# A change to a kernel

A Trainium2 kernel in raw Bass. Each change is traced through the code before it is run; then its result is given, and at the end why.

## The inputs

From the reference program:

~~~python
kernel_name = 'mk_conv_seq_d2_conv_nchw512_5059f5'
~~~

The reference program's inputs, by name, type and shape:

~~~text
x: float32 [8, 512, 128, 128]
L0_conv_w_down: float32 [256, 2, 3, 3]
L0_conv_w_conv: float32 [8, 2]
L0_conv_w_up: float32 [512]
L1_conv_bias: float32 [512]
L1_conv_up_filter: float32 [12]
L1_conv_down_filter: float32 [12]
~~~

## The kernel

This version passes the check below. Parts that the changes do not touch are left out, as marked.

~~~python
from contextlib import ExitStack
import numpy as np
import concourse.bass as bass
from concourse import mybir
ALU = mybir.AluOpType
ACT = mybir.ActivationFunctionType
AX = mybir.AxisListType
F32 = mybir.dt.float32
F32R = mybir.dt.float32r
P = 128
B, CH, H, W = 8, 512, 128, 128
C = CH // 2
CB = C // P
HO, WO = H // 2, W // 2
PX = HO * WO
TAPS = 2 * 3 * 3
K, N = 8, 2
KM_ITERS, EM_ITERS = 10, 10
EPS = 1e-6
FT = 12
UH, UW = 2 * H, 2 * W
SLOPE, GAIN = 0.2, 2.0 ** 0.5
QR = 16
NQ = HO // QR
IN_ROWS = 2 * QR + 1
V_ROWS = 10
T_ROWS = QR - V_ROWS
GR = P // B
G_PX = PX // GR
UNITS = B * CH // 2
GROUPS = UNITS // 2
def constants():
# ... lines 33 to 41 left out
    parts["before"] = np.broadcast_to((np.arange(K)[None] < np.arange(K)[:, None]).astype(np.float32), (P, K, K)).reshape(P, -1)
    s = np.linspace(0.0, HO - 1.0, H).astype(np.float32)
    i0 = np.floor(s).astype(np.int64)
    i1 = np.minimum(i0 + 1, HO - 1)
    f = (s - i0).astype(np.float32)
    lin = np.zeros((HO, H), np.float32)
    lin[i0, np.arange(H)] += np.float32(1) - f
    lin[i1, np.arange(H)] += f
    parts["lin"] = np.concatenate([lin, np.zeros((P - HO, H), np.float32)])
    pair = np.zeros((P, 2 * W), np.float32)
    pair[:WO, :W] = lin
    pair[WO:, W:] = lin
    parts["lin_pair"] = pair
    t = np.arange(FT)[None, :, None]
# ... lines 56 to 60 left out
    at, n = {}, 0
    for name, a in parts.items():
        at[name] = (n, n + a.shape[1])
        n += a.shape[1]
    return np.ascontiguousarray(np.concatenate(list(parts.values()), axis=1)), at
def build(nc, x, w_down, w_conv, w_up, bias, up_filter, down_filter, consts, out):
    at = constants()[1]
    ctx = ExitStack()
    with ctx:
        def sb(name, shape, dt=F32):
            return ctx.enter_context(nc.sbuf_tensor(name, shape, dt))
        def sem(name):
            return ctx.enter_context(nc.semaphore(name))
        conv_dram = nc.dram_tensor("conv_dram", (B * C, PX), F32, kind="Internal").ap()
        mean_dram = nc.dram_tensor("mean_dram", (B, K, PX), F32, kind="Internal").ap()
        bank = [ctx.enter_context(nc.psum_tensor(f"bank{i}", [P, 512], F32)) for i in range(8)]
# ... lines 77 to 90 left out
        wc_all = sb("wc_all", [P, K, N])
        def const(name):
            a, b = at[name]
            return cst[:, a:b]
        ident = const("ident")
        number = const("number")
        small_loaded = sem("small_loaded")
        taps_loaded = sem("taps_loaded")
        ready = sem("ready")
        def convolution():
            with ExitStack() as own:
                def sb(name, shape, dt=F32):
                    return own.enter_context(nc.sbuf_tensor(name, shape, dt))
                def sem(name):
                    return own.enter_context(nc.semaphore(name))
# ... lines 106 to 108 left out
                rows_in = [sb(f"rows_in{i}", [P, 2, IN_ROWS, W]) for i in range(2)]
                conv = [sb(f"conv{i}", [P, QR, WO]) for i in range(2)]
                in_loaded = [sem(f"in_loaded{i}") for i in range(2)]
                conv_stored = [sem(f"conv_stored{i}") for i in range(2)]
# ... lines 113 to 117 left out
                UB = CB * NQ
                order = [(i, kh, kw) for i in range(2) for kh in (1, 0, 2) for kw in (1, 0, 2)]
                def conv_in(n, i, kh, kw, r0, r1):
                    c0 = (1, 0, 1)[kw]
                    return rows_in[n % 2][:, i, 2 * r0 + kh:2 * (r1 - 1) + kh + 1:2, c0:c0 + 2 * (63 if kw == 0 else 64) - 1:2]
                block = own.enter_context(nc.Block())
                @block.sync
                def _(sp):
                    sp.dma_start(cst[:], consts[:, 0:n_small]).then_inc(small_loaded, 16)
                    with nc.allow_non_contiguous_dma(reason="a few small weights"):
                        sp.dma_start(tap_w[:], w_down.rearrange("(b c) i h w -> c b (i h w)", b=CB)).then_inc(small_loaded, 16)
                    sp.dma_start(up_f[:], up_filter.rearrange("(o t) -> o t", o=1).to_broadcast([P, FT])).then_inc(small_loaded, 16)
                    sp.dma_start(down_f[:], down_filter.rearrange("(o t) -> o t", o=1).to_broadcast([P, FT])).then_inc(small_loaded, 16)
                    sp.dma_start(w_up_all[:], w_up.rearrange("(o t) -> o t", o=1).to_broadcast([P, CH])).then_inc(small_loaded, 16)
                    sp.dma_start(wc_all[:].rearrange("p k n -> p (k n)"), w_conv.rearrange("k n -> (k n)").rearrange("(o t) -> o t", o=1).to_broadcast([P, K * N])).then_inc(small_loaded, 16)
                    for b in range(B):
                        sp.dma_start(bias_all[:, b * CH:(b + 1) * CH], bias.rearrange("(o t) -> o t", o=1).to_broadcast([P, CH])).then_inc(small_loaded, 16)
                    sp.dma_start(taps[:], consts[:, n_small:n_small + 2 * FT * UH]).then_inc(taps_loaded, 16)
                    def load(b, n, wait):
                        cb, q = n // NQ, n % NQ
                        if wait is not None:
                            sp.wait_ge(v_done, wait)
                            sp.wait_ge(t_done, wait)
                        lo = 1 if q == 0 else 0
                        src = x[bass.ds(b, 1)] if not isinstance(b, int) else x[b:b + 1]
                        src = src.rearrange("o (b c i) h w -> (o b) c i h w", b=CB, i=2)[cb]
                        sp.dma_start(rows_in[n % 2][:, :, lo:, :],
                                     src[:, :, 2 * QR * q - 1 + lo:2 * QR * (q + 1), :]).then_inc(in_loaded[n % 2], 16)
                    for n in range(UB):
                        load(0, n, n - 1 if n >= 2 else None)
                    with sp.Fori(1, B) as b:
                        for n in range(UB):
                            load(b, n, UB * b + n - 1)
                @block.vector
                def _(v):
                    v.memset(ones[:], 1.0).then_inc(ready, 1)
                    v.wait_ge(small_loaded, 16 * (6 + B))
                    v.tensor_tensor(diag[:], ident[:, None, :].to_broadcast([P, CB * TAPS, P]),
                                    tap_w[:].rearrange("p b t -> p (b t)")[:, :, None].to_broadcast([P, CB * TAPS, P]),
                                    ALU.mult).then_inc(diag_ready, 1)
                    v.wait_ge(taps_loaded, 16)
                    v.tensor_scalar(up_f[:], up_f[:], 2.0, None, ALU.mult).then_inc(ready, 1)
                    v.wait_ge(ready, 2)
                    n = 2
                    for t in range(FT):
                        for mat, f, k in ((up_t[:], up_f, 0), (down_t[:].rearrange("p j o -> p (j o)"), down_f, 1)):
                            where = taps[:, (k * FT + t) * UH:(k * FT + t + 1) * UH]
                            if t == 0:
                                v.tensor_scalar(mat, where, f[:, t:t + 1], None, ALU.mult).then_inc(ready, 1)
                            else:
                                v.wait_ge(ready, n - 1)
                                v.scalar_tensor_tensor(out=mat, in0=where, scalar=f[:, t:t + 1], in1=mat,
                                                       op0=ALU.mult, op1=ALU.add).then_inc(ready, 1)
                            n += 1
                    v.wait_ge(ready, n)
                    for full, high in ((up_t, up_h), (down_t, down_h)):
                        v.tensor_copy(high[:], full[:]).then_inc(ready, 1)
                    v.wait_ge(ready, n + 2)
                    for full, high, rest in ((up_t, up_h, up_l), (down_t, down_h, down_l)):
                        v.tensor_tensor(rest[:], full[:], high[:].bitcast(F32), ALU.subtract).then_inc(ready, 1)
                    def unit(b, n, first):
                        cb, q = n // NQ, n % NQ
                        v.wait_ge(in_loaded[n % 2], 16 * (n // 2 + 1) if first else (16 * (UB // 2)) * b + 16 * (n // 2 + 1))
                        if not (first and n < 2):
                            v.wait_ge(conv_stored[n % 2], 16 * (n // 2) if first else (16 * (UB // 2)) * b + 16 * (n // 2))
                        for s, (i, kh, kw) in enumerate(order):
                            r0 = 1 if (q == 0 and kh == 0) else 0
                            dst = conv[n % 2][:, r0:V_ROWS, (1 if kw == 0 else 0):]
                            w = tap_w[:, cb, (i * 3 + kh) * 3 + kw:(i * 3 + kh) * 3 + kw + 1]
                            src = conv_in(n, i, kh, kw, r0, V_ROWS)
                            last = s == TAPS - 1
                            if s == 0:
                                ins = v.tensor_scalar(dst, src, w, None, ALU.mult)
                            else:
                                v.wait_ge(vec_step, (TAPS - 1) * n + s if first else (TAPS - 1) * UB * b + ((TAPS - 1) * n + s))
                                ins = v.scalar_tensor_tensor(out=dst, in0=src, scalar=w, in1=dst, op0=ALU.mult, op1=ALU.add)
                            ins.then_inc(v_done if last else vec_step, 1)
                    for n in range(UB):
                        unit(0, n, True)
                    with v.Fori(1, B) as b:
                        for n in range(UB):
                            unit(b, n, False)
                @block.tensor
                def _(pe):
                    pe.wait_ge(diag_ready, 1)
                    def unit(b, n, first):
                        cb = n // NQ
                        pe.wait_ge(in_loaded[n % 2], 16 * (n // 2 + 1) if first else (16 * (UB // 2)) * b + 16 * (n // 2 + 1))
                        if not (first and n < 2):
                            pe.wait_ge(t_copied, n - 1 if first else UB * b + (n - 1))
                        acc = bank[n % 2][:, 0:T_ROWS * WO].rearrange("p (r w) -> p r w", r=T_ROWS)
                        for s, (i, kh, kw) in enumerate(order):
                            mm = pe.matmul(acc[:, :, (1 if kw == 0 else 0):],
                                           diag[:, cb * TAPS + (i * 3 + kh) * 3 + kw, :],
                                           conv_in(n, i, kh, kw, V_ROWS, QR), start=(s == 0), stop=(s == TAPS - 1),
                                           skip_group_check=True)
                        mm.then_inc(t_done, 1)
                    for n in range(UB):
                        unit(0, n, True)
                    with pe.Fori(1, B) as b:
                        for n in range(UB):
                            unit(b, n, False)
                @block.scalar
                def _(act):
                    def unit(b, n, first):
                        cb, q = n // NQ, n % NQ
                        act.wait_ge(t_done, n + 1 if first else UB * b + (n + 1))
                        if not (first and n < 2):
                            act.wait_ge(conv_stored[n % 2], 16 * (n // 2) if first else (16 * (UB // 2)) * b + 16 * (n // 2))
                        nc.scalar.activation(conv[n % 2][:, V_ROWS:, :].rearrange("p r w -> p (r w)"),
                                             bank[n % 2][:, 0:T_ROWS * WO], ACT.Copy).then_inc(t_copied, 1)
                        act.wait_ge(t_copied, n + 1 if first else UB * b + (n + 1))
                        act.wait_ge(v_done, n + 1 if first else UB * b + (n + 1))
                        rows = conv_dram[cb * P:(cb + 1) * P] if first else conv_dram[bass.ds(C * b + cb * P, P)]
                        act.dma_start(rows[:, q * QR * WO:(q + 1) * QR * WO],
                                      conv[n % 2][:].rearrange("p r w -> p (r w)")).then_inc(conv_stored[n % 2], 16)
                    for n in range(UB):
                        unit(0, n, True)
                    with act.Fori(1, B) as b:
                        for n in range(UB):
                            unit(b, n, False)
                    for i in range(2):
                        act.wait_ge(conv_stored[i], 16 * B * UB // 2)
        def clusters(soh, sohn):
            with ExitStack() as own:
                def sb(name, shape, dt=F32):
                    return own.enter_context(nc.sbuf_tensor(name, shape, dt))
                def sem(name):
                    return own.enter_context(nc.semaphore(name))
                NB = PX // P
# ... lines 248 to 273 left out
                same = sb("same", [P, K, K])
# ... lines 275 to 298 left out
                ITERS = KM_ITERS + 1
                STEPS = 11
                block = own.enter_context(nc.Block())
                @block.sync
                def _(sp):
                    for cb in range(CB):
                        sp.dma_start(xx[:, cb, :], conv_dram[cb * P:(cb + 1) * P]).then_inc(xx_loaded, 16)
                @block.vector
                def _(v):
                    n = 0
                    def chain(ins):
                        nonlocal n
                        n += 1
                        ins.then_inc(step, 1)
                        v.wait_ge(step, n)
# ... lines 314 to 321 left out
                    for cb in range(CB):
                        v.tensor_scalar(xs[:, cb, :], xx[:, cb, :], mn[:, cb:cb + 1], rng[:, cb:cb + 1],
                                        ALU.subtract, ALU.mult).then_inc(xs_ready, 1)
                    v.tensor_copy(wgt[:].rearrange("p b k -> p (b k)"), const("first_points")).then_inc(w_ready, 1)
                    for i in range(CB):
                        v.wait_ge(gram_mm, i + 1)
# ... lines 328 to 337 left out
                        def chain_r(ins):
                            nonlocal m
                            m += 1
                            ins.then_inc(step, 1)
                            v.wait_ge(step, r * STEPS + (base + m))
# ... lines 343 to 383 left out
                    chain(v.tensor_tensor(same[:], v_j, v_k, ALU.is_equal))
                    chain(v.tensor_tensor(same[:], same[:], const("before").rearrange("p (k j) -> p k j", k=K), ALU.mult))
                    chain(v.tensor_tensor(less[:], less[:], same[:], ALU.add))
                    chain(v.tensor_reduce(rank[:], less[:], AX.X, ALU.add))
# ... lines 388 to 397 left out
                def _(pe):
                    for t in range(NB * CB // 4):
                        cb, b0 = t % CB, 4 * (t // CB)
                        pe.wait_ge(xs_ready, cb + 1)
                        if t >= 4:
                            pe.wait_ge(tr_copied, t - 3)
                        for j in range(4):
                            mm = pe.transpose(bank[4 + t % 4][:, j * P:(j + 1) * P], xs[:, cb, (b0 + j) * P:(b0 + j + 1) * P], ident)
                        mm.then_inc(tr_ready, 1)
                    pe.wait_ge(tr_copied, NB * CB // 4)
                    for i in range(CB):
                        for t in range(NB):
                            mm = pe.matmul(bank[i][:, 0:C], xs_t[:, t, i * P:(i + 1) * P], xs_t[:, t, :],
                                           start=(t == 0), stop=(t == NB - 1))
                        mm.then_inc(gram_mm, 1)
                    pe.wait_ge(ready, 1)
                    with pe.Fori(0, ITERS) as r:
                        pe.wait_ge(w_ready, r + 2)
                        for i in range(CB):
                            for j in range(CB):
                                mm = pe.matmul(bank[2][:, i * K:(i + 1) * K], gram[:, j, i * P:(i + 1) * P], wgt[:, j, :],
                                               start=(j == 0), stop=(j == CB - 1))
                        mm.then_inc(xc_ready, 1)
                        pe.wait_ge(wx_ready, r + 1)
                        for j in range(CB):
                            mm = pe.matmul(bank[3][:, 0:K], ones[:], wx[:, j, :], start=(j == 0), stop=(j == CB - 1))
                        mm.then_inc(c2_ready, 1)
                        pe.wait_ge(oh_ready, r + 1)
                        for j in range(CB):
                            mm = pe.matmul(bank[4][:, 0:K], ones[:], oh[:, j, :], start=(j == 0), stop=(j == CB - 1))
                        mm.then_inc(cnt_ready, 1)
                    pe.wait_ge(w_ready, ITERS + 2)
                    for t in range(8):
                        if t >= 2:
                            pe.wait_ge(cl_copied, t - 1)
                        for j in range(CB):
                            mm = pe.matmul(bank[t % 2][0:K, :], ohn[:, j, :], xx[:, j, t * 512:(t + 1) * 512],
                                           start=(j == 0), stop=(j == CB - 1))
                        mm.then_inc(cl_mm, 1)
                    pe.wait_ge(sd_ready, 1)
                    pe.matmul(bank[5][:, 0:K], ones[0:K, :], spread_d[:], start=True, stop=True).then_inc(sp_bcast, 1)
                    pe.wait_ge(soh_ready, 1)
                    for j in range(CB):
                        mm = pe.matmul(bank[6][:, 0:K], ones[:], soh[:, j, :], start=(j == 0), stop=(j == CB - 1))
                    mm.then_inc(scnt_ready, 1)
                @block.scalar
                def _(act):
                    for t in range(NB * CB // 4):
                        cb, b0 = t % CB, 4 * (t // CB)
                        act.wait_ge(tr_ready, t + 1)
                        nc.scalar.activation(xs_t[:, b0:b0 + 4, cb * P:(cb + 1) * P],
                                             bank[4 + t % 4][:].rearrange("p (t c) -> p t c", t=4), ACT.Copy).then_inc(tr_copied, 1)
                    for t in range(8):
                        act.wait_ge(cl_mm, t + 1)
                        nc.scalar.activation(cl[:, t * 512:(t + 1) * 512], bank[t % 2][0:K, :], ACT.Copy).then_inc(cl_copied, 1)
                    act.wait_ge(cl_mean, 1)
                    nc.scalar.activation(xs[0:K, 0, :], cl[:], ACT.Square, bias=cl_neg[:, 0:1],
                                         accum_out=spread[:, 0:1]).then_inc(cl_spread, 1)
        def cluster_means(sohn):
            with ExitStack() as own:
                def sb(name, shape, dt=F32):
                    return own.enter_context(nc.sbuf_tensor(name, shape, dt))
                def sem(name):
                    return own.enter_context(nc.semaphore(name))
# ... lines 462 to 467 left out
                T = PX // 512
                block = own.enter_context(nc.Block())
                @block.sync
                def _(sp):
                    for b in range(B):
                        if b >= 2:
                            sp.wait_ge(cm_mm, T * (b - 1))
                        sp.dma_start(xb[b % 2][:], conv_dram[b * C:(b + 1) * C].rearrange("(j c) p -> c j p", j=CB)).then_inc(xb_loaded[b % 2], 16)
                @block.tensor
                def _(pe):
                    for b in range(B):
                        pe.wait_ge(xb_loaded[b % 2], 16 * (b // 2 + 1))
                        for t in range(T):
                            u = b * T + t
                            if u >= 4:
                                pe.wait_ge(cm_copied, u - 3)
                            for j in range(CB):
                                mm = pe.matmul(bank[u % 4][0:K, :], sohn[:, j, :], xb[b % 2][:, j, t * 512:(t + 1) * 512],
                                               start=(j == 0), stop=(j == CB - 1))
                            mm.then_inc(cm_mm, 1)
                @block.scalar
                def _(act):
                    for b in range(B):
                        if b >= 2:
                            act.wait_ge(cm_stored[b % 2], 16 * (b // 2))
                        for t in range(T):
                            u = b * T + t
                            act.wait_ge(cm_mm, u + 1)
                            nc.scalar.activation(cm[b % 2][:, t * 512:(t + 1) * 512], bank[u % 4][0:K, :], ACT.Copy).then_inc(cm_copied, 1)
                        act.wait_ge(cm_copied, T * (b + 1))
                        act.dma_start(mean_dram[b], cm[b % 2][:]).then_inc(cm_stored[b % 2], 16)
                    for i in range(2):
                        act.wait_ge(cm_stored[i], 16 * B // 2)
        def mixture(soh):
            with ExitStack() as own:
                def sb(name, shape, dt=F32):
                    return own.enter_context(nc.sbuf_tensor(name, shape, dt))
                def sem(name):
                    return own.enter_context(nc.semaphore(name))
                NK = N * K
                data = sb("data", [P, K, G_PX])
# ... lines 509 to 555 left out
                @block.sync
                def _(sp):
                    for b in range(B):
                        sp.dma_start(data[b * GR:(b + 1) * GR], mean_dram[b].rearrange("k (g p) -> g k p", g=GR)).then_inc(data_loaded, 16)
                @block.vector
                def _(v):
                    n = 0
                    def chain(ins, wait=True):
                        nonlocal n
                        n += 1
                        ins.then_inc(step, 1)
                        if wait:
                            v.wait_ge(step, n)
# ... lines 569 to 584 left out
                    PER = 1 + (NK - N) + 3 + N + 4 + 8
                    with v.Fori(0, EM_ITERS) as r:
                        m = 0
                        def chain_r(ins, wait=True):
                            nonlocal m
                            m += 1
                            ins.then_inc(step, 1)
                            if wait:
                                v.wait_ge(step, r * PER + (base + m))
                        chain_r(v.reciprocal(ivar[:], var[:]))
                        for k in range(K):
                            for i in range(N):
                                v.wait_ge(squared, r * NK + (k * N + i + 1))
                                src = sq[:, i * K + k, :]
                                s = ivar[:, i * K + k:i * K + k + 1]
                                if k == 0:
                                    v.tensor_scalar(maha[:, i, :], src, s, None, ALU.mult).then_inc(sq_used, 1)
                                else:
                                    v.wait_ge(sq_used if k == 1 else step, r * N + (i + 1) if k == 1 else r * PER + (base + 1 + (k - 2) * N + i + 1))
                                    chain_r(v.scalar_tensor_tensor(out=maha[:, i, :], in0=src, scalar=s, in1=maha[:, i, :],
                                                                   op0=ALU.mult, op1=ALU.add), False)
                        v.wait_ge(logs, 2 * r + 2)
                        chain_r(v.tensor_reduce(off[:], lvar[:].rearrange("p (n k) -> p n k", n=N), AX.X, ALU.add))
                        chain_r(v.tensor_scalar(off[:], off[:], float(K * np.log(2 * np.pi)), -0.5, ALU.add, ALU.mult))
                        chain_r(v.tensor_tensor(off[:], off[:], lwts[:], ALU.add))
                        for i in range(N):
                            chain_r(v.tensor_scalar(maha[:, i, :], maha[:, i, :], -0.5, off[:, i:i + 1], ALU.mult, ALU.add), i == N - 1)
                        chain_r(v.tensor_tensor(top[:], maha[:, 0, :], maha[:, 1, :], ALU.max))
                        v.tensor_tensor(maha[:], maha[:], top[:, None, :].to_broadcast([P, N, G_PX]), ALU.subtract).then_inc(shifted, 1)
                        v.wait_ge(expd, r + 1)
                        chain_r(v.tensor_tensor(top[:], resp[:, 0, :], resp[:, 1, :], ALU.add))
                        chain_r(v.reciprocal(top[:], top[:]))
                        chain_r(v.tensor_tensor(resp[:], resp[:], top[:, None, :].to_broadcast([P, N, G_PX]), ALU.mult))
                        for i in range(N):
                            for src, o in ((data, 0), (data2, NK)):
                                for k in range(K):
                                    v.tensor_tensor_reduce(out=scrap[:, k + K * (i if o == 0 else 1 - i), :],
                                                           in0=src[:, k, :], in1=resp[:, i, :], scale=1.0, scalar=0.0,
                                                           op0=ALU.mult, op1=ALU.add, accum_out=sums[:, o + i * K + k:o + i * K + k + 1]).then_inc(partial, 1)
                                v.wait_ge(partial, r * (4 * K + 1) + (2 * i + (o > 0) + 1) * K)
                        v.tensor_reduce(sums[:, 2 * NK:], resp[:], AX.X, ALU.add).then_inc(partial, 1)
                        v.wait_ge(total, r + 1)
                        chain_r(v.tensor_copy(tot[:], bank[3][:, 0:2 * NK + N]))
                        chain_r(v.reciprocal(inv_nk[:], tot[:, 2 * NK:]))
                        nk = inv_nk[:, :, None].to_broadcast([P, N, K])
                        chain_r(v.tensor_tensor(mu[:].rearrange("p (n k) -> p n k", n=N), tot[:, 0:NK].rearrange("p (n k) -> p n k", n=N), nk, ALU.mult), False)
                        chain_r(v.tensor_tensor(var[:].rearrange("p (n k) -> p n k", n=N), tot[:, NK:2 * NK].rearrange("p (n k) -> p n k", n=N), nk, ALU.mult))
                        chain_r(v.tensor_tensor(mu2[:], mu[:], mu[:], ALU.mult))
                        chain_r(v.tensor_tensor(var[:], var[:], mu2[:], ALU.subtract))
                        chain_r(v.tensor_scalar(var[:], var[:], EPS, EPS, ALU.add, ALU.max), False)
                        chain_r(v.tensor_scalar(wts[:], tot[:, 2 * NK:], 1.0 / PX, None, ALU.mult))
                        v.tensor_scalar(mu_neg[:], mu[:], -1.0, None, ALU.mult).then_inc(params, 1)
                        assert m == PER, (m, PER)
                    n = base + EM_ITERS * PER
                    v.wait_ge(params, EM_ITERS + 1)
                    chain(v.tensor_tensor(swap[:], var[:, 0:K], var[:, K:NK], ALU.is_gt), False)
                    chain(v.tensor_tensor(swd[:], mu[:, K:NK], mu[:, 0:K], ALU.subtract))
                    chain(v.tensor_copy(box[:, 0, :], mu[:, 0:K]), False)
                    chain(v.tensor_copy(box[:, 1, :], mu[:, K:NK]))
                    swi = swap[:].bitcast(mybir.dt.uint32)
                    chain(v.copy_predicated(box[:, 0, :], swi, mu[:, K:NK]), False)
                    chain(v.copy_predicated(box[:, 1, :], swi, mu[:, 0:K]))
                    chain(v.tensor_tensor(box[:], box[:], wc_all[:].rearrange("p k n -> p n k"), ALU.mult))
                    v.tensor_tensor(z[:], box[:, 0, :], box[:, 1, :], ALU.add).then_inc(z_ready, 1)
                    v.wait_ge(e_ready, 1)
                    chain(v.tensor_scalar(y[:], y[:], 1.0, None, ALU.add))
                    v.reciprocal(y[:], y[:]).then_inc(y_ready, 1)
                    v.wait_ge(yt_mm, 1)
                    chain(v.tensor_copy(y_t[:], bank[4][0:K, 0:P]), False)
                    chain(v.tensor_copy(soh_t[:], bank[5][0:K, 0:C]))
                    v.tensor_copy(y_b[:], y_t[:, 0:P:GR][:, :, None].to_broadcast([K, B, P])).then_inc(yb_ready, 1)
                    for b in range(B):
                        v.wait_ge(gate_mm, b + 1)
                        v.scalar_tensor_tensor(out=coef[:, b * CH:(b + 1) * CH].rearrange("p (c i) -> p c i", i=2),
                                               in0=bank[b % 2][:, 0:C, None].to_broadcast([P, C, 2]), scalar=1.0,
                                               in1=w_up_all[:].rearrange("p (c i) -> p c i", i=2),
                                               op0=ALU.add, op1=ALU.mult).then_inc(gate_used, 1)
                    v.wait_ge(gate_used, B)
                @block.tensor
                def _(pe):
                    pe.wait_ge(data_loaded, 16 * B)
                    pe.matmul(bank[0][:, 0:K], const("first_of_batch"), data[:, :, 0], start=True, stop=True)
                    pe.matmul(bank[0][:, K:NK], const("last_of_batch"), data[:, :, G_PX - 1], start=True, stop=True)
                    pe.wait_ge(moments, 1)
                    pe.matmul(bank[1][:, 0:K], const("same_batch"), sums[:, 0:K], start=True, stop=True).then_inc(moments_mm, 1)
                    pe.wait_ge(moments, 2)
                    pe.matmul(bank[2][:, 0:K], const("same_batch"), sums[:, K:2 * K], start=True, stop=True).then_inc(moments_mm, 1)
                    with pe.Fori(0, EM_ITERS) as r:
                        pe.wait_ge(partial, r * (4 * K + 1) + (4 * K + 1))
                        pe.matmul(bank[3][:, 0:2 * NK + N], const("same_batch"), sums[:], start=True, stop=True).then_inc(total, 1)
                    pe.wait_ge(y_ready, 1)
                    pe.transpose(bank[4][0:K, 0:P], y[:], ident)
                    for j in range(CB):
                        mm = pe.transpose(bank[5][0:K, j * P:(j + 1) * P], soh[:, j, :], ident)
                    mm.then_inc(yt_mm, 1)
                    pe.wait_ge(yb_ready, 1)
                    for b in range(B):
                        if b >= 2:
                            pe.wait_ge(gate_used, b - 1)
                        pe.matmul(bank[b % 2][:, 0:C], y_b[:, b, :], soh_t[:], start=True, stop=True).then_inc(gate_mm, 1)
                @block.scalar
                def _(act):
                    with act.Fori(0, EM_ITERS) as r:
                        act.wait_ge(params, r + 1)
                        nc.scalar.activation(lvar[:], var[:], ACT.Ln).then_inc(logs, 1)
                        nc.scalar.activation(lwts[:], wts[:], ACT.Ln).then_inc(logs, 1)
                        for k in range(K):
                            for i in range(N):
                                nc.scalar.activation(sq[:, i * K + k, :], data[:, k, :], ACT.Square,
                                                     bias=mu_neg[:, i * K + k:i * K + k + 1]).then_inc(squared, 1)
                        act.wait_ge(shifted, r + 1)
                        nc.scalar.activation(resp[:], maha[:], ACT.Exp).then_inc(expd, 1)
                    act.wait_ge(z_ready, 1)
                    nc.scalar.activation(y[:], z[:], ACT.Exp, scale=-1.0).then_inc(e_ready, 1)
        def resample():
            with ExitStack() as own:
                def sb(name, shape, dt=F32):
                    return own.enter_context(nc.sbuf_tensor(name, shape, dt))
                def sem(name):
                    return own.enter_context(nc.semaphore(name))
                img = [sb(f"img{i}", [P, 4, W]) for i in range(2)]
                low = [sb(f"low{i}", [HO, 2, WO]) for i in range(2)]
                low_v = [sb(f"low_v{i}", [P, H]) for i in range(2)]
                x_sum = [sb(f"x_sum{i}", [P, 2, W]) for i in range(2)]
                x_h = [sb(f"x_h{i}", [P, 2, W], F32R) for i in range(2)]
                x_l = [sb(f"x_l{i}", [P, 2, W], F32R) for i in range(2)]
                up1_h = [sb(f"up1_h{i}", [P, 2 * UH], F32R) for i in range(2)]
                up1_l = [sb(f"up1_l{i}", [P, 2 * UH], F32R) for i in range(2)]
                act_t = [sb(f"act_t{i}", [P, 2, UH]) for i in range(2)]
                act_l = [[sb(f"act_l{i}_{j}", [P, 2, UH]) for j in range(2)] for i in range(2)]
                dn1_h = [sb(f"dn1_h{i}", [P, 2, 2 * W], F32R) for i in range(2)]
                dn1_l = [sb(f"dn1_l{i}", [P, 2, 2 * W], F32R) for i in range(2)]
                res = [sb(f"res{i}", [P, 4, W]) for i in range(2)]
                img_loaded = [sem(f"img_loaded{i}") for i in range(2)]
                low_loaded = [sem(f"low_loaded{i}") for i in range(2)]
                res_stored = [sem(f"res_stored{i}") for i in range(2)]
                biased = sem("biased")
                b1_mm = sem("b1_mm")
                b1_out = sem("b1_out")
                b2_mm = sem("b2_mm")
                x_summed = sem("x_summed")
                x_high = sem("x_high")
                x_ready = sem("x_ready")
                u1_mm = sem("u1_mm")
                u1_high = sem("u1_high")
                u1_out = sem("u1_out")
                u2_mm = sem("u2_mm")
                slope_out = sem("slope_out")
                leaky_out = sem("leaky_out")
                d1_mm = sem("d1_mm")
                d1_high = sem("d1_high")
                d1_out = sem("d1_out")
                d2_mm = sem("d2_mm")
                res_ready = sem("res_ready")
                images = x.rearrange("b c h w -> h (b c) w")
                results = out.rearrange("b c h w -> h (b c) w")
                lows = conv_dram.rearrange("c (h w) -> h c w", h=HO)
                FIRST, LAST = -2, UNITS + 2
                LOOP0, LOOP1 = 8, UNITS - 4
                def schedule(eng, slot):
                    for u in range(FIRST, LOOP0):
                        slot(u, 0, u)
                    with eng.Fori(LOOP0 // 4, LOOP1 // 4) as r:
                        for m in range(4):
                            slot(None, r, m)
                    for u in range(LOOP1, LAST + 1):
                        slot(u, 0, u)
                def has(u, lag):
                    return u is None or 0 <= u - lag < UNITS
                def cnt(u, r, m, k, per=1, of=1):
                    if u is not None:
                        return (u + k) // of * per
                    return r * (4 // of * per) + (m + k) // of * per
                block = own.enter_context(nc.Block())
                @block.sync
                def _(sp):
                    def slot(u, r, m):
                        if m % 2 or not has(u, -4):
                            return
                        p = (m // 2) % 2
                        g4 = cnt(u, r, m, 4, per=4, of=2)
                        g2 = cnt(u, r, m, 4, per=2, of=2)
                        used = cnt(u, r, m, 2)
                        if u is None:
                            g4, g2, used = sp.snap(g4), sp.snap(g2), sp.snap(used)
                        if not (u is not None and u < 0):
                            sp.wait_ge(x_summed, used)
                        sp.dma_start(img[p][:], images[:, bass.ds(g4, 4), :] if u is None else images[:, g4:g4 + 4, :]).then_inc(img_loaded[p], 16)
                        sp.dma_start(low[p][:], lows[:, bass.ds(g2, 2), :] if u is None else lows[:, g2:g2 + 2, :]).then_inc(low_loaded[p], 16)
                    slot(-4, 0, -4)
                    schedule(sp, slot)
                @block.gpsimd
                def _(pool):
                    def slot(u, r, m):
                        if m % 2 or not has(u, -2):
                            return
                        p = ((m + 2) // 2) % 2
                        pool.wait_ge(img_loaded[p], cnt(u, r, m, 2 + 4, per=16, of=4))
                        g4 = cnt(u, r, m, 2, per=4, of=2)
                        bg = bias_all[:, bass.ds(g4, 4)] if u is None else bias_all[:, g4:g4 + 4]
                        nc.gpsimd.tensor_tensor(img[p][:], img[p][:], bg[:, :, None].to_broadcast([P, 4, W]), ALU.add).then_inc(biased, 1)
                    schedule(pool, slot)
                @block.tensor
                def _(pe):
                    pe.wait_ge(ready, 2 + 2 * FT + 4)
                    def slot(u, r, m):
                        group = m % 2 == 0 and has(u, -2)
                        p = m % 2
                        if group:
                            q = ((m + 2) // 2) % 2
                            pe.wait_ge(low_loaded[q], cnt(u, r, m, 2 + 4, per=16, of=4))
                            if not (u is not None and u < 0):
                                pe.wait_ge(x_summed, cnt(u, r, m, 2))
                            pe.matmul(bank[0][:, 0:H], low[q][:].rearrange("p c w -> p (c w)"), const("lin")[0:HO],
                                      start=True, stop=True).then_inc(b1_mm, 1)
                        if has(u, 0):
                            pe.wait_ge(x_ready, cnt(u, r, m, 1))
                            if not (u is not None and u < 1):
                                pe.wait_ge(u1_out, cnt(u, r, m, 0))
                            for i in range(2):
                                for k, (a, f) in enumerate(((x_h, up_h), (x_h, up_l), (x_l, up_h))):
                                    mm = pe.matmul(bank[1][:, i * UH:(i + 1) * UH], a[p][:, i, :], f[:], start=(k == 0), stop=(k == 2))
                            mm.then_inc(u1_mm, 1)
                        if has(u, 1):
                            pe.wait_ge(u1_out, cnt(u, r, m, 0))
                            for j in range(2):
                                if not (u is not None and u < 2):
                                    pe.wait_ge(leaky_out, cnt(u, r, m, -1, per=2) + (j - 1))
                                for k, (f, a) in enumerate(((up_h, up1_h), (up_l, up1_h), (up_h, up1_l))):
                                    mm = pe.matmul(bank[2 + j][:], f[:, j * P:(j + 1) * P], a[1 - p][:], start=(k == 0), stop=(k == 2))
                                mm.then_inc(u2_mm, 1)
                        if has(u, 2):
                            pe.wait_ge(leaky_out, cnt(u, r, m, -1, per=2))
                            if not (u is not None and u < 3):
                                pe.wait_ge(d1_out, cnt(u, r, m, -2))
                            for k in range(2):
                                for i in range(2):
                                    for j in range(2):
                                        mm = pe.matmul(bank[4][:, (k * 2 + i) * W:(k * 2 + i + 1) * W],
                                                       act_l[p][j][:, i, k * P:(k + 1) * P], down_t[:, j, :],
                                                       start=(j == 0), stop=(j == 1))
                            mm.then_inc(d1_mm, 1)
                        if has(u, 3):
                            pe.wait_ge(d1_out, cnt(u, r, m, -2))
                            if not (u is not None and u < 4):
                                pe.wait_ge(res_ready, cnt(u, r, m, -3))
                            for k in range(2):
                                for i, (f, a) in enumerate(((down_h, dn1_h), (down_l, dn1_h), (down_h, dn1_l))):
                                    mm = pe.matmul(bank[5][:, 0:2 * W], f[:, k, :], a[1 - p][:, k, :],
                                                   start=(k == 0 and i == 0), stop=(k == 1 and i == 2))
                            mm.then_inc(d2_mm, 1)
                        if group:
                            pe.wait_ge(b1_out, cnt(u, r, m, 4, of=2))
                            pe.matmul(bank[0][:, 0:2 * W], low_v[q][:], const("lin_pair"), start=True, stop=True).then_inc(b2_mm, 1)
                    schedule(pe, slot)
                @block.scalar
                def _(act):
                    def slot(u, r, m):
                        p = m % 2
                        if m % 2 == 0 and has(u, -2):
                            q = ((m + 2) // 2) % 2
                            act.wait_ge(b1_mm, cnt(u, r, m, 4, of=2))
                            nc.scalar.activation(low_v[q][:], bank[0][:, 0:H], ACT.Copy).then_inc(b1_out, 1)
                        if has(u, 0):
                            act.wait_ge(u1_mm, cnt(u, r, m, 1))
                            nc.scalar.activation(up1_h[p][:], bank[1][:], ACT.Copy).then_inc(u1_high, 1)
                        if has(u, 1):
                            for j in range(2):
                                act.wait_ge(u2_mm, cnt(u, r, m, 0, per=2) + (j - 1))
                                if not (u is not None and u < 2):
                                    act.wait_ge(leaky_out, cnt(u, r, m, -1, per=2) + (j - 1))
                                nc.scalar.activation(act_t[j][:].rearrange("p i h -> p (i h)"), bank[2 + j][:], ACT.Copy,
                                                     scale=SLOPE * GAIN).then_inc(slope_out, 1)
                        if has(u, 2):
                            act.wait_ge(d1_mm, cnt(u, r, m, -1))
                            nc.scalar.activation(dn1_h[p][:].rearrange("p k w -> p (k w)"), bank[4][:], ACT.Copy).then_inc(d1_high, 1)
                        if has(u, 3):
                            v = (m - 3) % 4
                            act.wait_ge(d2_mm, cnt(u, r, m, -2))
                            if v % 2 == 0 and not (u is not None and u < 7):
                                act.wait_ge(res_stored[v // 2], cnt(u, r, m, -3, per=16, of=4))
                            nc.scalar.activation(res[v // 2][:, 2 * (v % 2):2 * (v % 2) + 2, :].rearrange("p i w -> p (i w)"),
                                                 bank[5][:, 0:2 * W], ACT.Copy).then_inc(res_ready, 1)
                            if v % 2 == 1:
                                act.wait_ge(res_ready, cnt(u, r, m, -2))
                                g4 = (u - 4) * 2 if u is not None else r * 8 + (m - 4) * 2
                                act.dma_start(results[:, bass.ds(g4, 4), :] if u is None else results[:, g4:g4 + 4, :],
                                              res[v // 2][:]).then_inc(res_stored[v // 2], 16)
                    schedule(act, slot)
                    for i in range(2):
                        act.wait_ge(res_stored[i], 16 * GROUPS // 2)
                @block.vector
                def _(v):
                    def slot(u, r, m):
                        if has(u, -1):
                            n = (m + 1) % 4
                            v.wait_ge(b2_mm, cnt(u, r, m, 3, of=2))
                            v.wait_ge(biased, cnt(u, r, m, 3, of=2))
                            if not (u is not None and u < 1):
                                v.wait_ge(u1_mm, cnt(u, r, m, 0))
                            for i in range(2):
                                c0 = cnt(u, r, m, 1, per=2) + i
                                cf = coef[:, bass.ds(c0, 1)] if u is None else coef[:, c0:c0 + 1]
                                ins = v.scalar_tensor_tensor(out=x_sum[n % 2][:, i, :], in0=bank[0][:, (n % 2) * W:(n % 2 + 1) * W], scalar=cf,
                                                             in1=img[n // 2][:, 2 * (n % 2) + i, :], op0=ALU.mult, op1=ALU.add)
                            ins.then_inc(x_summed, 1)
                        if has(u, 3):
                            v.wait_ge(d1_high, cnt(u, r, m, -2))
                            v.tensor_tensor(dn1_l[1 - m % 2][:].rearrange("p k w -> p (k w)"), bank[4][:],
                                            dn1_h[1 - m % 2][:].rearrange("p k w -> p (k w)").bitcast(F32), ALU.subtract).then_inc(d1_out, 1)
                        if has(u, -1):
                            v.wait_ge(x_summed, cnt(u, r, m, 2))
                            v.tensor_copy(x_h[n % 2][:], x_sum[n % 2][:]).then_inc(x_high, 1)
                        if has(u, 0):
                            v.wait_ge(u1_high, cnt(u, r, m, 1))
                            v.tensor_tensor(up1_l[m % 2][:], bank[1][:], up1_h[m % 2][:].bitcast(F32), ALU.subtract).then_inc(u1_out, 1)
                        if has(u, -1):
                            v.wait_ge(x_high, cnt(u, r, m, 2))
                            v.tensor_tensor(x_l[n % 2][:], x_sum[n % 2][:], x_h[n % 2][:].bitcast(F32), ALU.subtract).then_inc(x_ready, 1)
                        if has(u, 1):
                            for j in range(2):
                                v.wait_ge(slope_out, cnt(u, r, m, 0, per=2) + (j - 1))
                                if not (u is not None and u < 3):
                                    v.wait_ge(d1_mm, cnt(u, r, m, -2))
                                v.scalar_tensor_tensor(out=act_l[1 - m % 2][j][:].rearrange("p i h -> p (i h)"), in0=bank[2 + j][:],
                                                       scalar=GAIN, in1=act_t[j][:].rearrange("p i h -> p (i h)"),
                                                       op0=ALU.mult, op1=ALU.max).then_inc(leaky_out, 1)
                    schedule(v, slot)
        soh = sb("soh", [P, CB, K])
        sohn = sb("sohn", [P, CB, K])
        convolution()
        clusters(soh, sohn)
        cluster_means(sohn)
        mixture(soh)
        resample()
_NAMES = ["x", "L0_conv_w_down", "L0_conv_w_conv", "L0_conv_w_up", "L1_conv_bias", "L1_conv_up_filter", "L1_conv_down_filter"]
def kernel(**inputs):
    import concourse.bacc as _bacc
    from concourse.bass_utils import run_bass_kernel_spmd as _run
    nc = _bacc.Bacc("TRN2", target_bir_lowering=False, num_devices=1)
    arrays, args = {}, []
    for name in _NAMES:
        a = np.ascontiguousarray(inputs[name])
        arrays[f"in_{name}"] = a
        args.append(nc.dram_tensor(f"in_{name}", a.shape, mybir.dt.from_np(a.dtype), kind="ExternalInput").ap())
    a = constants()[0]
    arrays["in_consts"] = a
    args.append(nc.dram_tensor("in_consts", a.shape, F32, kind="ExternalInput").ap())
    out = nc.dram_tensor("out_0", (B, CH, H, W), F32, kind="ExternalOutput").ap()
    build(nc, *args, out)
    r = _run(nc, [arrays], core_ids=[0])
    return r.results[0]["out_0"]
~~~

## The check

Each version is built for the chip and then run in the instruction-level simulator with its race detector on. The run must end, and the outputs must be finite and agree with the reference within bounds. A version can fail by a data race, a semaphore race, a deadlock, NaN or inf, wrong values, a read of memory that it has not written, or a refusal by the build. The simulator fills memory that was never written with NaN and refuses most reads of bytes that still belong to an earlier tile.

## Change 1, to the kernel above

~~~diff
--- before.py
+++ after.py
@@ -703,7 +703,7 @@
                 def sem(name):
                     return own.enter_context(nc.semaphore(name))
                 img = [sb(f"img{i}", [P, 4, W]) for i in range(2)]
-                low = [sb(f"low{i}", [HO, 2, WO]) for i in range(2)]
+                low = [sb(f"low{i}", [P, 2, WO]) for i in range(2)]
                 low_v = [sb(f"low_v{i}", [P, H]) for i in range(2)]
                 x_sum = [sb(f"x_sum{i}", [P, 2, W]) for i in range(2)]
                 x_h = [sb(f"x_h{i}", [P, 2, W], F32R) for i in range(2)]
@@ -719,6 +719,7 @@
                 low_loaded = [sem(f"low_loaded{i}") for i in range(2)]
                 res_stored = [sem(f"res_stored{i}") for i in range(2)]
                 biased = sem("biased")
+                padded = sem("padded")
                 b1_mm = sem("b1_mm")
                 b1_out = sem("b1_out")
                 b2_mm = sem("b2_mm")
@@ -770,11 +771,13 @@
                         if not (u is not None and u < 0):
                             sp.wait_ge(x_summed, used)
                         sp.dma_start(img[p][:], images[:, bass.ds(g4, 4), :] if u is None else images[:, g4:g4 + 4, :]).then_inc(img_loaded[p], 16)
-                        sp.dma_start(low[p][:], lows[:, bass.ds(g2, 2), :] if u is None else lows[:, g2:g2 + 2, :]).then_inc(low_loaded[p], 16)
+                        sp.dma_start(low[p][0:HO], lows[:, bass.ds(g2, 2), :] if u is None else lows[:, g2:g2 + 2, :]).then_inc(low_loaded[p], 16)
                     slot(-4, 0, -4)
                     schedule(sp, slot)
                 @block.gpsimd
                 def _(pool):
+                    for i in range(2):
+                        nc.gpsimd.memset(low[i][HO:P], 0.0).then_inc(padded, 1)
                     def slot(u, r, m):
                         if m % 2 or not has(u, -2):
                             return
@@ -787,6 +790,7 @@
                 @block.tensor
                 def _(pe):
                     pe.wait_ge(ready, 2 + 2 * FT + 4)
+                    pe.wait_ge(padded, 2)
                     def slot(u, r, m):
                         group = m % 2 == 0 and has(u, -2)
                         p = m % 2
@@ -795,7 +799,7 @@
                             pe.wait_ge(low_loaded[q], cnt(u, r, m, 2 + 4, per=16, of=4))
                             if not (u is not None and u < 0):
                                 pe.wait_ge(x_summed, cnt(u, r, m, 2))
-                            pe.matmul(bank[0][:, 0:H], low[q][:].rearrange("p c w -> p (c w)"), const("lin")[0:HO],
+                            pe.matmul(bank[0][:, 0:H], low[q][:].rearrange("p c w -> p (c w)"), const("lin"),
                                       start=True, stop=True).then_inc(b1_mm, 1)
                         if has(u, 0):
                             pe.wait_ge(x_ready, cnt(u, r, m, 1))
~~~

### Trace

1. Hunks in order.
- `low[i]` grows from [64, 2, 64] to [128, 2, 64] fp32.
- New semaphore `padded`.
- The sync load now writes `low[p][0:HO]`, partitions 0-63, still incrementing `low_loaded[p]` by 16.
- GpSimd gains two memsets of `low[i][HO:P]`, partitions 64-127, each incrementing `padded` by 1.
- TensorE gains `pe.wait_ge(padded, 2)` before its schedule.
- The `bank[0][:, 0:H]` matmul takes `const("lin")` whole, 128 rows, and `low[q][:]` now spans 128 partitions.

2. Space. A row of `low` is 2 × 64 × 4 = 512 bytes before and after. A tensor with fewer partitions still reserves its bytes on all 128, so SBUF use is unchanged. `resample` goes from 24 semaphores to 25, against the 256 on the core, of which some are reserved.

3. The load. `lows` is `conv_dram` viewed as "h c w" with h = 64, so `lows[:, g2:g2 + 2, :]` is [64, 2, 64], and `low[p][0:HO]` is [64, 2, 64]. By hand: u = -4 has p = (-2) % 2 = 0 and g2 = 0; u = -2 has p = 1, g2 = 2; r = 2, m = 0 has g2 = 2·4 + 4 = 12 = (8 + 4) // 2 · 2. With UNITS = 2048, `has(u, -4)` last holds at unit 2042 (r = 510, m = 2): g2 = 2040 + 6 = 2046, rows 2046-2047 of 2048. The shapes and indices are the earlier ones.

4. Can a memset collide with a load? The first two loads (u = -4, u = -2) have no wait and may be in flight with the memsets. The loads write partitions 0-63, the memsets 64-127; no byte is shared. No later instruction writes partitions 64-127, so the zeros stay for all 1024 groups.

5. Can the memset hit bytes that `mixture` still uses? `low` lies in SBUF released when `mixture`'s `ExitStack` closes, and the memset has no wait in front. The printed code counts on the end of an `nc.Block()` as the boundary between phases: `clusters` loads `conv_dram` with no wait on `conv_stored`, whose semaphores are already released, and `resample` opens with unwaited loads into `img[0]` over 128 partitions. The Trainium skill does not say what a block's end does. What the lines do show: the memset stands in the new block, behind that boundary, and `mixture` has no GpSimd stream and no printed store from SBUF left in flight.

6. Legality of the memset. GpSimd, SBUF target, fp32, start partition 64, 64 partitions, chosen through dim 0. No PSUM operand is involved. Cores 4-7 own those partitions.

7. Neighbours on GpSimd. The Trainium skill, "GPSIMD Engine Reference", warns that consecutive Pool instructions are no barrier between Q7 cores. The two memsets write different tensors and read nothing. The next instruction, `tensor_tensor(img[p][:], img[p][:], bg...)`, touches `img` and `bias_all` only. There is no dependency to guard.

8. The semaphore. `padded` gets exactly two increments, each attached to its memset, and has one wait, for 2. Only both completions meet it, so the wait is unambiguous. The memsets wait on nothing, so no cycle forms: `padded` reaches 2, and TensorE enters slot u = -2.

9. First read of each buffer. u = -2: q = 0, `low_loaded[0] >= (4 // 4) · 16 = 16`, met by the u = -4 load. u = 0: q = 1, `low_loaded[1] >= (6 // 4) · 16 = 16`, met by the u = -2 load. r = 2, m = 0: q = 1, 2·16 + 16 = 48, the third load of `low[1]`. u = 2044: q = 1, 2050 // 4 · 16 = 8192, the 512th. Each read has its lower half covered by `low_loaded` and its upper half by `padded`.

10. Reload against the matmul's read. `sp.wait_ge(x_summed, used)` is untouched. At u = 0 it needs 2, which follows `b2_mm`, `b1_out` and `b1_mm` of group 0, so the read of `low[0]` is complete before the overwrite.

11. The matmul. Stationary `low[q]` is [128, 128], moving `const("lin")` is [128, 128], both from partition 0; the output stays [128, 128] in `bank[0]` with `start=True`. Are rows 64-127 of `lin` written and finite? `parts["lin"] = np.concatenate([lin, np.zeros((P - HO, H))])` makes them zero, and `sp.dma_start(cst[:], consts[:, 0:n_small])` fills all partitions of `cst`. The declaration of `cst` and `n_small` is left out; `const("lin_pair")` is read on 128 partitions and lies beyond `lin`. The added terms are 0 × 0, so the sums keep their values.

12. Weighing. No fault was found. The riskiest new access is the matmul's read of `low[q]` partitions 64-127, which would otherwise be unwritten; the memsets write them and `pe.wait_ge(padded, 2)` orders the read after both. The version should pass.

Verdict before the run: it passes the check (chance of passing: 93 in 100).

### Result

The version failed with a data race.

~~~text
RaceCondition: Serialization hazard (Pool instruction with Q7 core 0 writing SBUF partitions 64-79 then Pool instruction with Q7 core 4 writing SBUF partitions 64-79): the earlier instruction is Pool instruction #6 and engine Pool is only synchronized with Pool instructions through #4 when the current instruction issues; two Q7 cores both reading, or both writing, the same 16 SBUF partitions at the same time can corrupt data and hang the Pool engine (seen on trn2 hardware). Make the Pool engine wait for the earlier instruction's completion before it issues the current one.
Earlier instruction:
I-2882 :  PL Memset out=[dt.float32@low1_set+8192:[[128, 64], [1, 128]]] mode=Const constant=0  update:S[padded]++1
Current instruction:
I-2884 :  PL TensorTensor wait:S[img_loaded0]>=16 out=[dt.float32@img0_set:[[512, 128], [1, 512]]] in=[dt.float32@img0_set:[[512, 128], [1, 512]], dt.float32@bias_all_set:[[4096, 128], [1, 4], [0, 128]]] op=AluOpType.add  update:S[biased]++1
~~~

## Trying a fix

The earlier instruction, Pool #6 (I-2882), is the change's memset of `low[1][HO:P]`; the current one, I-2884, is the first bias `tensor_tensor` on `img[0]`. Q7 cores are counted from an operand's start partition. The memset starts at 64, so core 0 writes 64-79; the add starts at 0, so core 4 writes 64-79. Different tensors do not remove the hazard. I-2884 waits only for `img_loaded0` >= 16, a load that says nothing of the memsets, so Pool is synchronized through #4 only. TensorE's wait on `padded` does not hold Pool. A repair can make Pool wait for both memsets before the first add: `padded` >= 2. The memsets share one start partition and need no wait between them; all later printed Pool adds start at 0. Starting the memsets at 0 would overwrite loaded rows.

~~~diff
--- before.py
+++ after.py
@@ -779,4 +779,5 @@
                     for i in range(2):
                         nc.gpsimd.memset(low[i][HO:P], 0.0).then_inc(padded, 1)
+                    pool.wait_ge(padded, 2)
                     def slot(u, r, m):
                         if m % 2 or not has(u, -2):
~~~

The Pool wait stands after both memsets and before every add, so all eight cores have finished before the core-to-partition mapping changes. `padded` ends at exactly 2 and now has two waiters; neither memset waits on anything, so no cycle forms. No space or semaphore is added. The remaining risk is a fault hidden behind the first one, such as the 128-row matmul's read of `const("lin")`, whose load bounds rest partly on left-out lines; it looks small. Chance of passing: 94 in 100.

The patched version passed the check.

The run confirms that the hazard is gone with Pool held at `padded` >= 2, and that the 128-row matmul gives values within bounds; the patched version was not run on a chip. The patch cures the fault and keeps the whole change. It gives up only the overlap of the memsets with the first bias add. The forecast's doubt about `const("lin")` rested on left-out lines.

## Why change 1 failed

The deciding rule comes from the message: two different Q7 cores must not both write, or both read, the same 16 partitions at once. It goes by partitions, not by bytes. Before the change the printed Pool instructions all spanned partitions 0-127, so each group of 16 kept its core and this rule asked for no wait between instructions. The message reports corruption and hangs seen on trn2. A chip run: not run.

The trace in hindsight. Step 6 stated "Cores 4-7 own those partitions" as a fact, assuming that the fixed mapping also holds for an instruction that starts at partition 64. It does not: the message puts core 0 on 64-79, so cores 0-3 write 64-127.

Step 7 reached the right pair and closed it wrongly: the add "touches `img` and `bias_all` only. There is no dependency to guard." It compared tensors, while the cores conflict by partition group.

The printed code showed the opening. `low[i][HO:P]` is the only printed Pool operand that does not start at partition 0, `img[p][:]` covers partitions 64-127 as well, and in the failing version `padded` is waited on by `pe` alone. With the cited warning that Pool instructions are no barrier between cores, that left an unordered overlap, which step 12 should have ranked as the riskiest new access instead of the matmul's read. The patched version adds the missing wait on GpSimd.

The counts in steps 2, 3, 9 and 10 hold on recount.

To carry over. When a change gives a GpSimd compute instruction an operand whose start partition differs from its neighbours' on that engine, compare the partition ranges, not the tensors, and count the cores from each start. Where different cores would both write, or both read, the same 16 partitions, check that GpSimd is held until the earlier instruction has completed. A wait by another engine counts only if GpSimd in turn waits, directly or through other engines, for something that engine signals after it.
